# A change to a kernel

A Trainium2 kernel in raw Bass. Each change is traced through the code before it is run; then its result is given, and at the end why.

## The kernel

This version passes the check below. Parts that the changes do not touch are left out, as marked.

~~~python
from contextlib import ExitStack
import numpy as np
import concourse.bass as bass
from concourse import mybir
ALU = mybir.AluOpType
ACT = mybir.ActivationFunctionType
F32 = mybir.dt.float32
BF16 = mybir.dt.bfloat16
U32 = mybir.dt.uint32
I32 = mybir.dt.int32
AX_X = mybir.AxisListType.X
P = 128
D = 512
DC = D // P
SEQ = 512
NQ = 4
NH = 8
DH = 16
UT = 256
EPS = 1e-5
E = 16
K = 4
I = 192
IR = I - P
EARLY = 16
PARTS = 3
RW = 529
CW = D
TOK = D + E
ROWS = 6 * DH
MROWS = 2
MEM = 3
# ... lines 33 to 36 left out
def attention(nc, T, io, shared, keep, scratch):
    x, wq, wk, wv, memory, memory_norm, memory_weight, router_w, e_bias = io
    NU = T // UT
    ctx = ExitStack()
    def sb(name, shape, dt=F32):
        return ctx.enter_context(nc.sbuf_tensor(name, shape, dt))
    def sem(name):
        return ctx.enter_context(nc.semaphore(name))
    w_sb = sb("w_sb", [P, DC, D + 2 * P])
# ... lines 46 to 48 left out
    identb = sb("identb", [P, P], BF16)
    before = sb("before", [P, P], BF16)
# ... lines 51 to 57 stand in the diff
    mv = sb("mv", [P, 2, 2])
    rs = sb("rs", [P, 4, 2])
    qf = sb("qf", [P, NQ + 1, UT])
    rest = sb("rest", [P, NQ + 1, UT])
    parts = sb("parts", [P, NQ + 1, PARTS, UT], BF16)
    sg = sb("sg", [P, NQ, UT])
# ... lines 64 to 70 stand in the diff
    prob = sb("prob", [P, 4, NQ, SEQ])
    mx = sb("mx", [P, 2, 16])
    mb = sb("mb", [P, 2, 2, 16], BF16)
# ... lines 74 to 80 stand in the diff
    tokf = sb("tokf", [P, 2])
    xn2T = sb("xn2T", [P, DC, UT])
    stats2 = sb("stats2", [P, 2, 6])
    mv2 = sb("mv2", [P, 2, 2])
    rs2 = sb("rs2", [P, 4, 2])
    rt = sb("rt", [P, 3, 2, E])
# ... lines 87 to 89 left out
    mk = sb("mk", [P, 2, K, E])
    mw = sb("mw", [P, 2, K, E])
    mkb = sb("mkb", [P, 2, E], BF16)
    wk4 = sb("wk4", [P, 3, 2, K])
    rk = sb("rk", [P, 2, 2, E])
    slotf = sb("slotf", [P, 2, K])
    slot_now = sb("slot_now", [P, 2, K], U32)
# ... lines 97 to 99 left out
    ps_misc = ctx.enter_context(nc.psum_tensor("ps_misc", [P, SEQ], F32))
    misc_b = ps_misc[:, :].bitcast(BF16)
    identf, iota16, iotap, ebase, cnt, zero = (keep[k] for k in ("identf", "iota16", "iotap", "ebase", "cnt", "zero"))
    QK, XM, SUM, XN2, XS = (scratch[k] for k in ("QK", "XM", "SUM", "XN2", "XS"))
    X2 = SUM[0][0:T].rearrange("(u t p) d -> u t p d", t=2, p=P)
    s_w = sem("s_weights")
    s_ws = sem("s_shared_expert_weights")
    s_eb = sem("s_router_weights")
    s_const = sem("s_constants")
    s_cst = sem("s_constants_dve")
    s_cstp = sem("s_constants_pool")
    s_gate = sem("s_gate")
    s_x = sem("s_x_loaded")
    s_bn = sem("s_bn")
    s_mv = sem("s_mean_var")
    s_rst = sem("s_rstd_steps")
    s_rstd = sem("s_rstd")
    s_xn = sem("s_xn")
    s_xnTp = sem("s_xnT_in_psum")
    s_xnT = sem("s_xnT")
    s_proj = sem("s_proj_in_psum")
    s_qf = sem("s_qkv_in_sbuf")
    s_v = sem("s_v")
    s_eq = sem("s_exp_q")
# ... lines 124 to 129 stand in the diff
    s_rn = sem("s_mem_norm_steps")
    s_amp = sem("s_mem_in_psum")
    s_am = sem("s_mem_read")
    s_xa = sem("s_x_added")
    s_rl = sem("s_relu_q")
    s_xmst = sem("s_xm_stored")
# ... lines 136 to 145 left out
    s_vs = sem("s_vs")
# ... lines 147 to 149 left out
    s_rec = sem("s_o_reciprocal")
    s_o = sem("s_o")
# ... lines 152 to 158 stand in the diff
    s_bn2 = sem("s_bn2")
    s_mv2 = sem("s_mean_var2")
    s_rst2 = sem("s_rstd2_steps")
    s_rstd2 = sem("s_rstd2")
    s_xn2 = sem("s_xn2")
    s_xn2Tp = sem("s_xn2T_in_psum")
    s_xn2T = sem("s_xn2T")
    s_lg = sem("s_logits")
    s_el = sem("s_exp_logits")
    s_rt = sem("s_router_steps")
# ... lines 169 to 174 stand in the diff
    s_plg = sem("s_pool_gate")
    s_dvg = sem("s_dve_gate")
# ... lines 177 to 216 stand in the diff
    block = ctx.enter_context(nc.Block())
    @block.sync
    def _(sp):
        def wait(s, n):
            sp.wait_ge(s, n)
# ... lines 222 to 231 stand in the diff
            if k == 0:
                wait(s_qk, QK_DMAS * 2 * (b // 2) + 2 * QK_DMAS)
            src = QK[bass.ds(b, 1), k]
            q = src[:, 0:NQ].rearrange("o q r t -> (o r) q t")
            kk = src[:, NQ].rearrange("o r t -> (o r) t")
            for to, n in ((0, 3), (3, 2), (5, 1)):
                sp.dma_start(qs[to * DH:(to + n) * DH, k], q[0:n * DH]).then_inc(s_stage[k], 16)
            for to, part in enumerate((0, 0, 0, 1, 1, 2)):
                sp.dma_start(ks[to * DH:(to + 1) * DH, k], kk[part * DH:(part + 1) * DH]).then_inc(s_stage[k], 16)
        def max_rows(g, k):
            wait(s_mT, g + 1)
            for part in range(MROWS):
# ... lines 244 to 291 stand in the diff
        sp.dma_start(iotap[:], scratch["c_iotap"]).then_inc(s_const, 16)
        sp.dma_start(rest[:, 0, 0:P], scratch["c_before"]).then_inc(s_const, 16)
        sp.dma_start(gate[:, 0:1], memory_weight.partition_broadcast(P)).then_inc(s_const, 16)
        sp.dma_start(w_sb[:, :, 0:D], wq).then_inc(s_w, 16)
        sp.dma_start(w_sb[:, :, D:D + P], wk).then_inc(s_w, 16)
        sp.dma_start(w_sb[:, :, D + P:], wv).then_inc(s_w, 16)
        sp.dma_start(mem_sb[:, 0:P], memory).then_inc(s_w, 16)
        sp.dma_start(mem_sb[:, P:P + 1], memory_norm).then_inc(s_w, 16)
        sp.dma_start(rw_sb[:], router_w).then_inc(s_eb, 16)
        sp.dma_start(eb_sb[:], e_bias.partition_broadcast(P)).then_inc(s_eb, 16)
        sp.dma_start(ebase[:], scratch["c_ebase"]).then_inc(s_eb, 16)
        for k in ("sgu", "sdn", "sdnr"):
# ... lines 304 to 310 stand in the diff
            pool.wait_ge(s, n)
            pool.sem_inc(s_plg, 1)
        def copy(out, in_):
            return pool.tensor_scalar(out, in_, 1.0, 0.0, ALU.mult, ALU.add)
        pool.memset(zero[:], 0.0).then_inc(s_zero, 1)
        pool.memset(half[:], -0.5).then_inc(s_cstp, 1)
        pool.memset(vs[:], 0.0).then_inc(s_cstp, 1)
# ... lines 318 to 327 left out
        def rstd(u, mv_, rs_, ready, steps, done):
            wait(ready, 2 * u + 2)
            var = mv_[:, :, 1]
            pool.tensor_scalar(rs_[:, 0, :], var, 1.0, EPS, ALU.mult, ALU.add).then_inc(steps, 1)
            wait(steps, 5 * u + 1)
            pool.tensor_tensor(rs_[:, 1, :], rs_[:, 0, :], half[:], ALU.pow).then_inc(steps, 1)
            wait(steps, 5 * u + 2)
            pool.tensor_tensor(rs_[:, 2, :], rs_[:, 0, :], rs_[:, 1, :], ALU.mult).then_inc(steps, 1)
            wait(steps, 5 * u + 3)
            pool.tensor_tensor(rs_[:, 2, :], rs_[:, 2, :], rs_[:, 1, :], ALU.mult).then_inc(steps, 1)
            wait(steps, 5 * u + 4)
# ... lines 339 to 355 stand in the diff
            for h in range(NH):
# ... lines 357 to 389 stand in the diff
            for t in range(2):
                for j in range(K):
                    at = slot_now[:, t, j:j + 1]
# ... lines 393 to 412 stand in the diff
                        stage_v(b, k, g)
                    at(8 * k + p)
        clear_sums()
        phases(body, lambda: prologue(of_a), lambda: epilogue(of_c))
        pool.wait_ge(s_sct, (NU - 1) * 2 * K * 16)
        pool.wait_ge(s_clear, 16 * 3)
    @block.scalar
    def _(act):
# ... lines 421 to 462 stand in the diff
                               ACT.Copy).then_inc(s_xn2T, 1)
            def exp_logits():
# ... lines 465 to 473 stand in the diff
                    act.wait_ge(s_sc, n + 1)
                    if q == 0 and not (isinstance(g, int) and g < 3):
                        act.wait_ge(s_pv, 4 * g + s - 11)
                    act.activation(prob[:, s, q], ps_exp[:, q % 2], ACT.Exp, scale=SCALE).then_inc(s_exp, 1)
# ... lines 478 to 501 left out
    def _(dve):
# ... lines 503 to 521 left out
        dve.sem_inc(s_misc, 1)
        dve.wait_ge(s_w, 16 * 5)
        dve.tensor_scalar(mem_sb[:, 0:P], mem_sb[:, 0:P], gate[:, 1:2], None, ALU.mult).then_inc(s_memw, 1)
        def gated(s, n):
            dve.wait_ge(s, n)
            dve.sem_inc(s_dvg, 1)
        def stats_of(u, t, src, st, mv_, bn, done):
            dve.bn_stats(st[:, t], src).then_inc(bn, 1)
# ... lines 530 to 580 stand in the diff
                link(dve.tensor_tensor(rt[:, 2], rt[:, 1], eb_sb[:, :].unsqueeze(1).to_broadcast([P, 2, E]), ALU.add), 3)
            def best():
                for t in range(2):
                    link(dve.max(top8[:, t], rt[:, 2, t]), 4 + t)
                for t in range(2):
                    link(dve.max_index(idx8[:, t], top8[:, t], rt[:, 2, t]), 6 + t)
            def chosen():
                link(dve.tensor_copy(idxf[:], idx8[:, :, 0:K]), 8)
# ... lines 589 to 625 stand in the diff
                if not (isinstance(g, int) and g < 3):
                    dve.wait_ge(s_mTp, g - 2)
                dve.tensor_scalar(mb[:, j, 0], mx[:, j], -1.0, None, ALU.mult).then_inc(s_mh, 1)
                dve.wait_ge(s_mh, g)
                dve.scalar_tensor_tensor(mb[:, j, 1], mx[:, j], -1.0, mb[:, j, 0], ALU.mult, ALU.subtract).then_inc(s_mb, 1)
            def maxima(g, k, s, p):
                dve.wait_ge(s_maxp, 8 * g + 2 * s + p + 1)
                dve.tensor_reduce(mx[:, k % 2, 4 * s + 2 * p:4 * s + 2 * p + 2], ps_max[:, p], AX_X,
                                  ALU.max).then_inc(s_maxd, 1)
            def o_out(g, k):
                v = ps_misc[:, :].rearrange("p (n e) -> p n e", e=32)
                dve.wait_ge(s_otp, g - 2)
                dve.reciprocal(rec[:, :].unsqueeze(2), v[:, :, DH:DH + 1]).then_inc(s_rec, 1)
# ... lines 639 to 645 stand in the diff
                    for half_ in range(2):
                        p = 2 * s + half_
# ... lines 648 to 656 left out
    def _(pe):
        pe.wait_ge(s_const, 16 * 5)
        pe.wait_ge(s_cst, 5)
        last_use = []
# ... lines 661 to 663 left out
        def set_free(s, n):
            last_use[:] = [(s, n)]
        def transposes(src, t, ready, n, done):
            pe.wait_ge(ready, n)
            for i in range(DC):
# ... lines 669 to 682 stand in the diff
                                       w_sb[:, i, D + P:D + 2 * P], start=(i == 0), stop=(i == DC - 1))
                mm.then_inc(s_proj, 1)
                set_free(s_v, a + 1)
            def a_q(j, part):
                steps = [(q, i) for q in range(2) for i in range(DC)]
                if part == 0:
                    free_misc()
                for q, i in steps[(0, 3, 6)[part]:(3, 6, 8)[part]]:
                    o = (2 * j + q) * P
                    mm = pe.matmul(ps_misc[:, q * UT:(q + 1) * UT], w_sb[:, i, o:o + P], xnT[:, i], start=(i == 0),
                                   stop=(i == DC - 1))
                if part == 2:
                    mm.then_inc(s_proj, 1)
                    set_free(s_qf, 3 * a + (3, 2)[j])
            def a_k(part):
                if part == 0:
                    free_misc()
                    if isinstance(a, int) and a == 0:
                        pe.wait_ge(s_w, 16 * 5)
                    pe.wait_ge(s_xnT, 2 * a + 2)
                for i in (0, 1) if part == 0 else (2, 3):
                    mm = pe.matmul(ps_misc[:, 0:UT], w_sb[:, i, D:D + P], xnT[:, i], start=(i == 0), stop=(i == DC - 1))
                if part == 1:
                    mm.then_inc(s_proj, 1)
                    set_free(s_qf, 3 * a + 1)
            def a_mem(n):
                free_misc()
                if isinstance(a, int) and a == 0 and n == 0:
                    pe.wait_ge(s_memw, 1)
                pe.wait_ge(s_sig, a + 1)
                for i, (t, q) in enumerate(MEM_ROUNDS[n]):
                    mm = pe.matmul(ps_misc[:, i * (P + 1):(i + 1) * (P + 1)], sig[:, q, t * P:(t + 1) * P], mem_sb[:],
# ... lines 715 to 727 stand in the diff
                set_free(s_xn2T, 2 * c + t + 1)
            def c_logits():
                if isinstance(c, int) and c == 0:
# ... lines 731 to 739 left out
            def c_rank():
                free_misc()
                pe.wait_ge(s_mkb, c + 1)
                for to, terms in enumerate((((before, 0),), ((before, 1), (ones, 0)), ((ones, 0), (ones, 1)))):
                    for n, (m, t) in enumerate(terms):
                        mm = pe.matmul(ps_misc[:, to * E:(to + 1) * E], m[:], mkb[:, t], start=(n == 0),
# ... lines 746 to 756 stand in the diff
                if s == 0 and p == 0:
# ... lines 758 to 763 left out
            def scores(g, k, s, qs_):
                kk = (k + 2) % 4
# ... lines 766 to 795 left out
            for k, g in heads_of(b):
                for s in range(4):
                    for half_ in range(2):
# ... lines 799 to 811 left out
                        at(8 * k + p)
                        if p == 2 and runs(g, 1, NG + 1):
# ... lines 814 to 823 stand in the diff
    NT = T // P
    NR = NT * K + E
# ... lines 826 to 835 left out
    def sb(name, shape, dt=F32):
        return ctx.enter_context(nc.sbuf_tensor(name, shape, dt))
    def sem(name):
        return ctx.enter_context(nc.semaphore(name))
    identf, iota16, iotap, ebase, cnt, zero = (keep[k] for k in ("identf", "iota16", "iotap", "ebase", "cnt", "zero"))
    SUM, XN2, XS = (scratch[k] for k in ("SUM", "XN2", "XS"))
# ... lines 842 to 878 left out
    s_x = [sem(f"f_x_loaded{r}") for r in range(4)]
# ... lines 880 to 936 left out
        def wait(s, n):
            sp.wait_ge(s, n)
            sp.sem_inc(s_spg, 1)
        def load_x(pair):
            for i in range(2):
                if pair.kind == SHARED:
                    sp.dma_start(xt[:, pair.slot(i), 0:D], XN2[bass.ds(pair.t[i], 1)].rearrange("o p d -> (o p) d")).then_inc(
                        s_x[pair.slot(i)], 16)
                else:
                    row = sp.value_load(tab[0:1, 0, bass.ds(pair.j[i], 1)], min_val=0, max_val=ZERO_ROW)
                    sp.dma_start(xt[:, pair.slot(i)], XS[bass.ds(row, P)]).then_inc(s_x[pair.slot(i)], 16)
# ... lines 948 to 990 left out
        def wait(s, n):
            pool.wait_ge(s, n)
            pool.sem_inc(s_plg, 1)
# ... lines 994 to 1029 left out
        def body(before, pair, following, later):
            if before.exists and before.kind == ROUTED:
                add_rows(before)
# ... lines 1033 to 1082 left out
        def body(before, pair, following, later):
            silu(pair)
            if following.exists:
                x_out(following)
            if before.exists and not before.late:
                y_out(before)
            if before.exists and before.kind == SHARED and not before.late:
                store(before)
# ... lines 1091 to 1094 left out
        steps = [0]
# ... lines 1096 to 1176 left out
        def body(before, pair, following, later):
            if before.exists:
                hT_out(before)
            if pair.kind == ROUTED:
                weights(pair)
            hidden(pair)
            if pair.kind == ROUTED:
                tokens(pair)
            if before.exists and before.kind == ROUTED:
                add_at(before)
            if isinstance(pair.h, int) and pair.h < 3:
                (experts_of_tiles, onehots, tables)[pair.h]()
            if before.exists and before.late:
                late_sum(before)
# ... lines 1191 to 1240 left out
        def body(before, pair, following, later):
            if is_at(pair, H0):
                pe.wait_ge(s_tab, 1)
            e_before, e = experts(before), experts(pair)
            gate_up(pair, 0, e[0])
            if before.exists:
                transpose_h(before)
            gate_up(pair, 1, e[1])
            if following.exists:
                transpose_x(following)
            if before.exists:
                down(before, e_before)
# ... lines 1253 to 1261 left out
    NU = T // UT
# ... lines 1263 to 1272 left out
        keep = kept(nc, ctx, T)
# ... lines 1274 to 1292 left out
def kept(nc, ctx, T):
    def sb(name, shape, dt=F32):
        return ctx.enter_context(nc.sbuf_tensor(name, shape, dt))
    return {"identf": sb("identf", [P, P]), "iota16": sb("iota16", [P, E]), "iotap": sb("iotap", [P, 1]),
            "ebase": sb("ebase", [P, E]), "cnt": sb("cnt", [P, 1, E]), "zero": sb("zero", [P, RW]),
            "last_rows": sb("last_rows", [P, 2, RW]), "last_slots": sb("last_slots", [P, 2, K], U32),
            "sgu": sb("sgu_sb", [P, DC, 2 * I]), "sdn": sb("sdn_sb", [P, D]), "sdnr": sb("sdnr_sb", [P, D])}
def kernel(L0_attn_x, L0_attn_Wq, L0_attn_Wk, L0_attn_Wv, L0_attn_memory, L0_attn_memory_norm, L0_attn_memory_weight,
# ... lines 1301 to 1304 left out
    def chunks(w, rows=P):
# ... lines 1306 to 1308 left out
    B, S, _ = x.shape
    T = B * S
# ... lines 1311 to 1337 left out
~~~

## The check

Each version is built for the chip and then run in the instruction-level simulator with its race detector on. The run must end, and the outputs must be finite and agree with the reference within bounds. A version can fail by a data race, a semaphore race, a deadlock, NaN or inf, wrong values, a read of memory that it has not written, or a refusal by the build. The simulator fills memory that was never written with NaN and refuses most reads of bytes that still belong to an earlier tile.

## Change 1, to the kernel above

~~~diff
--- before.py
+++ after.py
@@ -51,7 +51,7 @@
     ones = sb("ones", [P, P], BF16)
     gate = sb("gate", [P, 4])
     half = sb("half", [P, 2])
-    x_sb = sb("x_sb", [P, 2, 2, D])
+    x_sb = sb("x_sb", [P, 3, 2, D])
     xn = sb("xn", [P, 2, D])
     xnT = sb("xnT", [P, DC, UT])
     stats = sb("stats", [P, 2, 6])
@@ -64,7 +64,7 @@
     sig = sb("sig", [P, NQ, UT])
     rn = sb("rn", [P, 2, MEM])
     am = sb("am", [P, 2, D])
-    v_all = sb("v_all", [P, T // P, P])
+    v_all = sb("v_all", [P, 12, P])
     qs = sb("qs", [P, 4, NQ, SEQ], BF16)
     ks = sb("ks", [P, 4, SEQ], BF16)
     vs = sb("vs", [P, 4, 4, 32])
@@ -74,7 +74,7 @@
     mT = sb("mT", [32, 2, P], BF16)
     oT = sb("oT", [P, SEQ])
     rec = sb("rec", [P, 16])
-    o_all = sb("o_all", [P, 8, 16, 4, DH])
+    o_all = sb("o_all", [P, 4, 16, 4, DH])
     xm_sb = sb("xm_sb", [P, 2, D])
     x2 = sb("x2", [P, 2, D])
     xn2 = sb("xn2", [P, 2, RW])
@@ -124,6 +124,7 @@
     s_eq1 = sem("s_exp_q_minus_1")
     s_sig = sem("s_sigma")
     s_split = sem("s_split_steps")
+    s_splitd = sem("s_split_steps_dve")
     s_parts = sem("s_parts")
     s_qk = sem("s_qk_stored")
     s_memw = sem("s_memory_weighted")
@@ -152,7 +153,8 @@
     s_misc = sem("s_misc_free")
     s_xml = sem("s_xm_loaded")
     s_x2 = sem("s_x2")
-    s_x2st = sem("s_x2_xn2_stored")
+    s_x2st = sem("s_x2_stored")
+    s_xn2st = sem("s_xn2_stored")
     s_zero = sem("s_zero_rows")
     s_clear = sem("s_sums_cleared")
     s_tok = sem("s_token_numbers")
@@ -169,6 +171,8 @@
     s_mkb = sem("s_chosen")
     s_rkp = sem("s_rank_in_psum")
     s_rt2 = sem("s_slot_steps")
+    s_wt = sem("s_weights_of_chosen")
+    s_rk = sem("s_ranks")
     s_slot = sem("s_slots")
     s_sct = sem("s_scattered")
     s_spg = sem("s_sp_gate")
@@ -177,40 +181,40 @@
     QK_DMAS = NH * 16
     STAGED = 9 * 16
     ROUTER = 13
-    SLOTS = 6
+    SLOTS = 7
     NB = NU
     def phases(body, first, last):
         first()
         for b in range(NB + 1):
-            body(b + 2 if b + 2 < NU else None, b, b - 3 if b >= 3 else None)
+            body(b)
         last()
     def heads_of(b):
         return [(k, 4 * b + k) for k in range(4)]
     PLACES = 32
-    APART_C = 13
+    APART_C = 12
     MEM_ROUNDS = [[(0, 0), (0, 1), (0, 2)], [(0, 3), (1, 0), (1, 1)], [(1, 2), (1, 3)]]
-    def schedule(of_a, of_next, of_c):
+    def schedule(of_a, of_c, b):
+        tables = [(of_c(c), by) for c, by in ((b - 3, 0), (b - 2, PLACES)) if c >= 0]
+        tables += [(of_a(a), by) for a, by in ((b + 2, 0), (b + 3, PLACES)) if a < NU]
         def at(place):
-            for table, p in ((of_a, place), (of_next, place - PLACES), (of_c, place)):
-                for task in table.get(p, []):
+            for table, by in tables:
+                for task in table.get(place - by, []):
                     task()
         return at
-    def next_of(a):
-        return None if a is None or (isinstance(a, int) and a == NU - 1) else a + 1
     def ends(tables):
-        for p in range(-PLACES, 4 * PLACES):
+        for p in range(-PLACES, 5 * PLACES):
             for table, by in tables:
                 for task in table.get(p - by, []):
                     task()
     def part(table, lo, hi):
         return {p: tasks for p, tasks in table.items() if lo <= p < hi}
     def prologue(of_a):
-        ends([(part(of_a(0), -PLACES, 23), 0), (part(of_a(1), -PLACES, 23), 28), (part(of_a(0), 23, PLACES), 22),
-              (part(of_a(1), 23, PLACES), 32), (part(of_a(2), -PLACES, 0), 80)])
+        ends([(part(of_a(0), -PLACES, 22), 0), (part(of_a(1), -PLACES, 22), 28), (part(of_a(0), 22, PLACES), 30),
+              (part(of_a(1), 22, PLACES), 40), (part(of_a(2), -PLACES, 0), 82)])
     def epilogue(of_c):
-        ends([(of_c(NU - 2), 0), (of_c(NU - 1), APART_C)])
+        ends([(part(of_c(NU - 2), 0, PLACES), 0), (of_c(NU - 1), APART_C)])
     def xn2_of(c):
-        return keep["last_rows"] if isinstance(c, int) and c == NU - 1 else xn2
+        return keep["last_rows"] if c == NU - 1 else xn2
     def runs(g, lo, hi):
         return lo <= g < hi if isinstance(g, int) else True
     NG = 4 * NB
@@ -222,10 +226,12 @@
             sp.sem_inc(s_spg, 1)
         def store_xm(a):
             wait(s_xa, a + 1)
-            sp.dma_start(XM[bass.ds(a, 1)].rearrange("o t p d -> (o p) t d"), am[:]).then_inc(s_xmst, 16)
+            sp.dma_start(XM[a].rearrange("t p d -> p t d"), am[:]).then_inc(s_xmst, 16)
         def load_x(a):
             rows = x.rearrange("(u t p) d -> p u t d", p=P, t=2)
-            sp.dma_start(x_sb[:, bass.ds(a % 2, 1)], rows[:, bass.ds(a, 1), :, :]).then_inc(s_x, 16)
+            if a >= 3:
+                wait(s_xa, a - 2)
+            sp.dma_start(x_sb[:, a % 3], rows[:, a]).then_inc(s_x, 16)
         def stage_head(b, k, g):
             if not (isinstance(g, int) and g < 4):
                 wait(s_sc, 16 * g - 48)
@@ -244,48 +250,45 @@
                 sp.dma_start(qs[ROWS + part:ROWS + part + 1, k].rearrange("p q (s j) -> p (q s) j", j=P),
                              mT[16 * part:16 * part + 16, k % 2]).then_inc(s_mrow[k], 16)
         def load_xm(c):
-            if not (isinstance(c, int) and c == 0):
+            if c > 0:
                 wait(s_x2, 2 * c)
             wait(s_xmst, 16 * c + 16)
-            sp.dma_start(xm_sb[:], XM[bass.ds(c, 1)].rearrange("o t p d -> (o p) t d")).then_inc(s_xml, 16)
-        def next_x(a):
-            if next_of(a) is not None:
-                if not (isinstance(a, int) and a == 0):
-                    wait(s_xa, a)
-                load_x(a + 1)
+            sp.dma_start(xm_sb[:], XM[c].rearrange("t p d -> p t d")).then_inc(s_xml, 16)
         def store_x2(c):
             wait(s_x2, 2 * c + 2)
-            sp.dma_start(X2[bass.ds(c, 1)].rearrange("o t p d -> (o p) t d"), x2[:]).then_inc(s_x2st, 16)
+            sp.dma_start(X2[c].rearrange("t p d -> p t d"), x2[:]).then_inc(s_x2st, 16)
         def store_xn2(c):
             wait(s_xn2, 2 * c + 2)
-            sp.dma_start(XN2[bass.ds(c, 1)].rearrange("o t p d -> (o p) t d"), xn2_of(c)[:, :, 0:D]).then_inc(s_x2st, 16)
-        def body(a, b, c):
+            sp.dma_start(XN2[c].rearrange("t p d -> p t d"), xn2_of(c)[:, :, 0:D]).then_inc(s_xn2st, 16)
+        def body(b):
             for k, g in heads_of(b):
                 if runs(g, 0, NG):
                     stage_head(b, k, g)
                 if runs(g, 2, NG + 2):
                     max_rows(g - 2, (k + 2) % 4)
-                if k == 0 and c is not None:
-                    load_xm(c)
+                if k == 0 and b == 0:
+                    load_x(3)
+                    store_xm(0)
+                if k == 0 and b >= 3:
+                    store_x2(b - 3)
                 if k == 1:
-                    next_x(a)
-                    if a is not None:
-                        store_xm(a - 1)
-                    elif isinstance(b, int) and b == NB - 2:
-                        store_xm(NU - 1)
-                if k == 2 and c is not None:
-                    store_x2(c)
-                if k == 3 and c is not None:
-                    store_xn2(c)
+                    if b + 4 < NU:
+                        load_x(b + 4)
+                    if b + 1 < NU:
+                        store_xm(b + 1)
+                    if b >= 2:
+                        load_xm(b - 2)
+                    if b >= 3:
+                        store_xn2(b - 3)
         def first():
-            next_x(0)
-            next_x(1)
-            store_xm(0)
+            load_x(1)
+            load_x(2)
         def last():
-            for c in (NU - 2, NU - 1):
-                load_xm(c)
-                store_x2(c)
-                store_xn2(c)
+            store_x2(NU - 2)
+            load_xm(NU - 1)
+            store_xn2(NU - 2)
+            store_x2(NU - 1)
+            store_xn2(NU - 1)
         load_x(0)
         sp.dma_start(identf[:], scratch["c_identf"]).then_inc(s_const, 16)
         sp.dma_start(iota16[:], scratch["c_iota16"]).then_inc(s_const, 16)
@@ -304,7 +307,8 @@
             sp.dma_start(keep[k][:], shared[k]).then_inc(s_ws, 16)
         phases(body, first, last)
         sp.wait_ge(s_ws, 48)
-        sp.wait_ge(s_x2st, 32 * NU)
+        sp.wait_ge(s_x2st, 16 * NU)
+        sp.wait_ge(s_xn2st, 16 * NU)
     @block.gpsimd
     def _(pool):
         def wait(s, n):
@@ -339,17 +343,32 @@
             pool.tensor_scalar(rs_[:, 2, :], rs_[:, 2, :], -0.5, 1.5, ALU.mult, ALU.add).then_inc(steps, 1)
             wait(steps, 5 * u + 5)
             pool.tensor_tensor(rs_[:, 3, :], rs_[:, 1, :], rs_[:, 2, :], ALU.mult).then_inc(done, 1)
+        def norm(a, t):
+            if a > 0:
+                wait(s_xnTp, 2 * a)
+            wait(s_rstd, a + 1)
+            pool.tensor_scalar(xn[:, t], x_sb[:, a % 3, t], mv[:, t, 0:1], rs[:, 3, t:t + 1], ALU.subtract,
+                               ALU.mult).then_inc(s_xn, 1)
+        def norm2(c, t):
+            if 0 < c < NU - 1:
+                wait(s_sct, 2 * K * 16 * c)
+                wait(s_xn2st, 16 * c)
+                wait(s_xn2Tp, 2 * c)
+            wait(s_rstd2, c + 1)
+            pool.tensor_scalar(xn2_of(c)[:, t, 0:D], x2[:, t], mv2[:, t, 0:1], rs2[:, 3, t:t + 1], ALU.subtract,
+                               ALU.mult).then_inc(s_xn2, 1)
         def split(a, chunk):
             wait(s_qf, 3 * a + 2 + chunk)
-            if chunk == 0 and not (isinstance(a, int) and a == 0):
+            if chunk == 0 and a > 0:
                 wait(s_qk, QK_DMAS * a)
+            steps = 3 * (a if a < 2 else 2 * a - 2 + chunk)
             of = slice(2, NQ + 1) if chunk == 0 else slice(0, 2)
             copy(parts[:, of, 0], qf[:, of]).then_inc(s_split, 1)
-            wait(s_split, 6 * a + 3 * chunk + 1)
+            wait(s_split, steps + 1)
             pool.tensor_tensor(rest[:, of], qf[:, of], parts[:, of, 0], ALU.subtract).then_inc(s_split, 1)
-            wait(s_split, 6 * a + 3 * chunk + 2)
+            wait(s_split, steps + 2)
             copy(parts[:, of, 1], rest[:, of]).then_inc(s_split, 1)
-            wait(s_split, 6 * a + 3 * chunk + 3)
+            wait(s_split, steps + 3)
             pool.tensor_tensor(parts[:, of, 2], rest[:, of], parts[:, of, 1], ALU.subtract).then_inc(s_parts, 1)
         def store_split(a):
             wait(s_parts, 2 * a + 2)
@@ -357,33 +376,49 @@
                 dst = QK[bass.ds(2 * (a // 2) + h // 4, 1), h % 4].rearrange("o q (s d) t -> (o d) (q s) t", d=DH)
                 pool.dma_start(dst[:, :, bass.ds((a % 2) * UT, UT)],
                                parts[h * DH:(h + 1) * DH].rearrange("p q s t -> p (q s) t")).then_inc(s_qk, 16)
-        def elu(a):
-            wait(s_eq1, a + 1)
-            wait(s_rl, a + 1)
-            pool.tensor_tensor(sig[:], sig[:], sg[:], ALU.subtract).then_inc(s_sig, 1)
+        def elu(a, j):
+            wait(s_eq1, 2 * a + (2, 1)[j])
+            wait(s_rl, 2 * a + (2, 1)[j])
+            of = slice(2 * j, 2 * j + 2)
+            pool.tensor_tensor(sig[:, of], sig[:, of], sg[:, of], ALU.subtract).then_inc(s_sig, 1)
         def add_x(a):
             wait(s_am, MEM * a + MEM)
-            pool.tensor_tensor(am[:], am[:], x_sb[:, bass.ds(a % 2, 1)].rearrange("p o t d -> p (o t) d"),
-                               ALU.add).then_inc(s_xa, 1)
-        def residual(c, t):
+            pool.tensor_tensor(am[:], am[:], x_sb[:, a % 3], ALU.add).then_inc(s_xa, 1)
+        def residual(c):
             wait(s_xml, 16 * c + 16)
             wait(s_o, 8 * (c // 2) + 8)
-            if not (isinstance(c, int) and c == 0):
-                wait(s_x2st, 32 * c)
-            for hf in range(2):
-                ring = (2 * (c // 2) + hf) % 8
-                o = o_all[:, bass.ds(ring, 1), bass.ds((2 * (c % 2) + t) * NQ, NQ)].rearrange("p r q h d -> p (r q) (h d)")
-                x4 = x2[:, t].rearrange("p (q v f) -> p q v f", q=NQ, v=2)[:, :, hf]
-                m4 = xm_sb[:, t].rearrange("p (q v f) -> p q v f", q=NQ, v=2)[:, :, hf]
-                last = pool.tensor_tensor(x4, o, m4, ALU.add)
-            last.then_inc(s_x2, 1)
+            if c > 0:
+                wait(s_x2st, 16 * c)
+            for t in range(2):
+                for hf in range(2):
+                    o = o_all[:, (2 * (c // 2) + hf) % 4, (2 * (c % 2) + t) * NQ:(2 * (c % 2) + t + 1) * NQ].rearrange(
+                        "p q h d -> p q (h d)")
+                    x4 = x2[:, t].rearrange("p (q v f) -> p q v f", q=NQ, v=2)[:, :, hf]
+                    m4 = xm_sb[:, t].rearrange("p (q v f) -> p q v f", q=NQ, v=2)[:, :, hf]
+                    last = pool.tensor_tensor(x4, o, m4, ALU.add)
+                last.then_inc(s_x2, 1)
         def stage_v(b, k, g):
-            if not (isinstance(g, int) and g < 4):
+            if g >= 4:
                 wait(s_pv, 4 * g - 12)
             if k == 0:
                 wait(s_v, 2 * (b // 2) + 2)
-            src = v_all[:, bass.ds((b // 2) * 4, 4), bass.ds((b % 2) * 4 * DH + k * DH, DH)]
-            pool.tensor_copy(vs[:, k, :, 0:DH], src).then_inc(s_vs, 1)
+            at = 4 * (b // 2 % 3)
+            of = (b % 2) * 4 * DH + k * DH
+            pool.tensor_copy(vs[:, k, :, 0:DH], v_all[:, at:at + 4, of:of + DH]).then_inc(s_vs, 1)
+        def slots(c):
+            wait(s_wt, c + 1)
+            def link(ins, n):
+                ins.then_inc(s_rt2, 1)
+                wait(s_rt2, SLOTS * c + n)
+            pool.tensor_tensor(xn2_of(c)[:, :, CW:CW + E], rt[:, 2], wk4[:, 2, :, 0:1].to_broadcast([P, 2, E]), ALU.mult)
+            link(pool.tensor_tensor(rk[:, 1], rk[:, 0], ebase[:, :].unsqueeze(1).to_broadcast([P, 2, E]), ALU.add), 1)
+            link(pool.tensor_tensor(mw[:], mk[:], rk[:, 1].unsqueeze(2).to_broadcast([P, 2, K, E]), ALU.mult), 2)
+            for n, w in enumerate((8, 4, 2)):
+                link(pool.tensor_tensor(mw[:, :, :, 0:w], mw[:, :, :, 0:w], mw[:, :, :, w:2 * w], ALU.add), 3 + n)
+            link(pool.tensor_tensor(slotf[:].unsqueeze(3), mw[:, :, :, 0:1], mw[:, :, :, 1:2], ALU.add), 6)
+            link(pool.tensor_scalar(tokf[:], tokf[:], float(UT), None, ALU.add), 7)
+            pool.tensor_scalar(xn2_of(c)[:, :, TOK:TOK + 1].bitcast(U32), tokf[:, :].unsqueeze(2), -float(UT), None, ALU.add)
+            pool.tensor_copy((keep["last_slots"] if c == NU - 1 else slot_now)[:], slotf[:]).then_inc(s_slot, 1)
         def scatter(c):
             wait(s_slot, c + 1)
             wait(s_xn2, 2 * c + 2)
@@ -393,20 +428,20 @@
                     pool.indirect_dma_start(XS, bass.IndirectOffsetOnAxis(ap=at, axis=0), xn2_of(c)[:, t],
                                              None).then_inc(s_sct, 16)
         def of_a(a):
-            if a is None:
-                return {}
-            return {-23: [lambda: rstd(a, mv, rs, s_mv, s_rst, s_rstd)],
-                    10: [lambda: split(a, 0)], 16: [lambda: split(a, 1)], 20: [lambda: elu(a), lambda: store_split(a)],
-                    31: [lambda: add_x(a)]}
+            of = {-24: [lambda: rstd(a, mv, rs, s_mv, s_rst, s_rstd)], 10: [lambda: split(a, 0)], 14: [lambda: elu(a, 1)],
+                  18: [lambda: store_split(a)], 21: [lambda: elu(a, 0)], 31: [lambda: add_x(a)]}
+            if a >= 2:
+                of[-23] = [lambda: norm(a, 0), lambda: norm(a, 1)]
+                of[16] = [lambda: split(a, 1)]
+            return of
         def of_c(c):
-            if c is None:
-                return {}
-            of = {3: [lambda: residual(c, 0), lambda: residual(c, 1)], 8: [lambda: rstd(c, mv2, rs2, s_mv2, s_rst2, s_rstd2)]}
-            if not (isinstance(c, int) and c == NU - 1):
-                of[29] = [lambda: scatter(c)]
+            of = {-10: [lambda: residual(c)], -1: [lambda: rstd(c, mv2, rs2, s_mv2, s_rst2, s_rstd2)],
+                  0: [lambda: norm2(c, 0), lambda: norm2(c, 1)], 23: [lambda: slots(c)]}
+            if c < NU - 1:
+                of[24] = [lambda: scatter(c)]
             return of
-        def body(a, b, c):
-            at = schedule(of_a(a), of_a(next_of(a)), of_c(c))
+        def body(b):
+            at = schedule(of_a, of_c, b)
             for k, g in heads_of(b):
                 for p in range(8):
                     if p == 1 and runs(g, 0, NG):
@@ -421,42 +456,43 @@
         act.wait_ge(s_const, 16 * 5)
         act.activation(gate[:, 1:2], gate[:, 0:1], ACT.Exp, scale=-1.0).then_inc(s_gate, 1)
         def of_a(a):
-            if a is None:
-                return {}
             def xnT_out(t):
                 act.wait_ge(s_xnTp, 2 * a + t + 1)
                 act.activation(xnT[:, :, t * P:(t + 1) * P], ps_misc[:, :].rearrange("p (c t) -> p c t", c=DC),
                                ACT.Copy).then_inc(s_xnT, 1)
             def v_out():
-                act.wait_ge(s_proj, 4 * a + 3)
-                act.activation(v_all[:, bass.ds(2 * a, 2)], ps_misc[:, 0:UT].rearrange("p (t f) -> p t f", t=2),
+                act.wait_ge(s_proj, 4 * a + 1)
+                if a >= 6:
+                    act.wait_ge(s_vs, 8 * (a // 2 - 2))
+                at = 2 * (a % 6)
+                act.activation(v_all[:, at:at + 2], ps_misc[:, 0:UT].rearrange("p (t f) -> p t f", t=2),
                                ACT.Copy, scale=gate[:, 3:4]).then_inc(s_v, 1)
+            def k_out():
+                act.wait_ge(s_proj, 4 * a + 2)
+                if a > 0:
+                    act.wait_ge(s_parts, 2 * a)
+                act.activation(qf[:, NQ], ps_misc[:, 0:UT], ACT.Copy).then_inc(s_qf, 1)
             def q_out(j):
-                act.wait_ge(s_proj, 4 * a + (4, 2)[j])
+                act.wait_ge(s_proj, 4 * a + (4, 3)[j])
                 act.activation(qf[:, 2 * j:2 * j + 2], ps_misc[:, :].rearrange("p (q t) -> p q t", q=2),
                                ACT.Copy).then_inc(s_qf, 1)
-            def k_out():
-                act.wait_ge(s_proj, 4 * a + 1)
-                if not (isinstance(a, int) and a == 0):
-                    act.wait_ge(s_parts, 2 * a)
-                act.activation(qf[:, NQ], ps_misc[:, 0:UT], ACT.Copy).then_inc(s_qf, 1)
-            def exp_q():
-                act.wait_ge(s_qf, 3 * a + 3)
-                if not (isinstance(a, int) and a == 0):
-                    act.wait_ge(s_sig, a)
-                act.activation(sg[:], qf[:, 0:NQ], ACT.Exp).then_inc(s_eq, 1)
-            def below():
-                act.wait_ge(s_eq, a + 1)
-                act.activation(sg[:], sg[:], ACT.Relu, bias=1.0, scale=-1.0).then_inc(s_eq1, 1)
-            def relu_q():
-                if not (isinstance(a, int) and a == 0):
+            def exp_q(j):
+                act.wait_ge(s_qf, 3 * a + (3, 2)[j])
+                if a > 0:
+                    act.wait_ge(s_sig, 2 * a)
+                act.activation(sg[:, 2 * j:2 * j + 2], qf[:, 2 * j:2 * j + 2], ACT.Exp).then_inc(s_eq, 1)
+            def below(j):
+                act.wait_ge(s_eq, 2 * a + (2, 1)[j])
+                act.activation(sg[:, 2 * j:2 * j + 2], sg[:, 2 * j:2 * j + 2], ACT.Relu, bias=1.0,
+                               scale=-1.0).then_inc(s_eq1, 1)
+            def relu_q(j):
+                if a > 0:
                     act.wait_ge(s_amp, MEM * a)
-                act.activation(sig[:], qf[:, 0:NQ], ACT.Relu).then_inc(s_rl, 1)
-            return {-12: [lambda: xnT_out(0)], -11: [lambda: xnT_out(1)], 1: [k_out], 7: [lambda: q_out(1)], 9: [v_out],
-                    15: [lambda: q_out(0)], 17: [exp_q], 18: [below], 20: [relu_q]}
+                act.activation(sig[:, 2 * j:2 * j + 2], qf[:, 2 * j:2 * j + 2], ACT.Relu).then_inc(s_rl, 1)
+            return {-12: [lambda: xnT_out(0)], -11: [lambda: xnT_out(1)], -3: [v_out], 1: [k_out], 7: [lambda: q_out(1)],
+                    8: [lambda: exp_q(1)], 9: [lambda: below(1)], 13: [lambda: relu_q(1)], 15: [lambda: q_out(0)],
+                    16: [lambda: exp_q(0)], 20: [lambda: below(0)], 21: [lambda: relu_q(0)]}
         def of_c(c):
-            if c is None:
-                return {}
             def xn2T_out(t):
                 act.wait_ge(s_xn2Tp, 2 * c + t + 1)
                 act.activation(xn2T[:, :, t * P:(t + 1) * P], ps_misc[:, :].rearrange("p (c t) -> p c t", c=DC),
@@ -465,9 +501,9 @@
                 act.wait_ge(s_lg, c + 1)
                 act.activation(rt[:, 0], ps_misc[:, 0:2 * E].rearrange("p (t e) -> p t e", t=2), ACT.Exp,
                                scale=-1.0).then_inc(s_el, 1)
-            return {12: [lambda: xn2T_out(0)], 16: [lambda: xn2T_out(1)], 17: [exp_logits]}
-        def body(a, b, c):
-            at = schedule(of_a(a), of_a(next_of(a)), of_c(c))
+            return {4: [lambda: xn2T_out(0)], 8: [lambda: xn2T_out(1)], 9: [exp_logits]}
+        def body(b):
+            at = schedule(of_a, of_c, b)
             def exps(g, s, qs_):
                 for q in qs_:
                     n = 16 * g + 4 * s + q - 32
@@ -530,51 +566,56 @@
             gated(bn, 2 * u + t + 1)
             dve.bn_aggr(mv_[:, t], st[:, t]).then_inc(done, 1)
         def of_a(a):
-            if a is None:
-                return {}
-            def x_of(t):
-                return x_sb[:, bass.ds(a % 2, 1), t].rearrange("p o d -> p (o d)")
             def a_stats(t):
                 gated(s_x, 16 * a + 16)
-                stats_of(a, t, x_of(t), stats, mv, s_bn, s_mv)
+                stats_of(a, t, x_sb[:, a % 3, t], stats, mv, s_bn, s_mv)
             def a_norm(t):
                 dve.wait_ge(s_rstd, a + 1)
-                if not (isinstance(a, int) and a == 0):
+                if a > 0:
                     dve.wait_ge(s_xnTp, 2 * a)
-                dve.tensor_scalar(xn[:, t], x_of(t), mv[:, t, 0:1], rs[:, 3, t:t + 1], ALU.subtract, ALU.mult).then_inc(s_xn, 1)
+                dve.tensor_scalar(xn[:, t], x_sb[:, a % 3, t], mv[:, t, 0:1], rs[:, 3, t:t + 1], ALU.subtract,
+                                  ALU.mult).then_inc(s_xn, 1)
+            def a_split():
+                def link(ins, n):
+                    ins.then_inc(s_splitd, 1)
+                    gated(s_splitd, 3 * a + n)
+                gated(s_qf, 3 * a + 3)
+                if a > 0:
+                    gated(s_qk, QK_DMAS * a)
+                link(dve.tensor_copy(parts[:, 0:2, 0], qf[:, 0:2]), 1)
+                link(dve.tensor_tensor(rest[:, 0:2], qf[:, 0:2], parts[:, 0:2, 0], ALU.subtract), 2)
+                link(dve.tensor_copy(parts[:, 0:2, 1], rest[:, 0:2]), 3)
+                dve.tensor_tensor(parts[:, 0:2, 2], rest[:, 0:2], parts[:, 0:2, 1], ALU.subtract).then_inc(s_parts, 1)
             def mem_out(n):
                 pieces = MEM_ROUNDS[n]
                 dve.wait_ge(s_amp, MEM * a + n + 1)
                 sums_ = ps_misc[:, 0:len(pieces) * (P + 1)].rearrange("p (i f) -> p i f", f=P + 1)
                 dve.reciprocal(rn[:, n % 2, 0:len(pieces)].unsqueeze(2), sums_[:, :, P:P + 1]).then_inc(s_rn, 1)
                 dve.wait_ge(s_rn, MEM * a + n + 1)
-                if n == 0 and not (isinstance(a, int) and a == 0):
+                if n == 0 and a > 0:
                     dve.wait_ge(s_xmst, 16 * a)
                 to = am[:, :, :].rearrange("p t d -> p (t d)")[:, n * MEM * P:(n * MEM + len(pieces)) * P]
                 dve.tensor_tensor(to.rearrange("p (i f) -> p i f", f=P), sums_[:, :, 0:P],
                                   rn[:, n % 2, 0:len(pieces)].unsqueeze(2).to_broadcast([P, len(pieces), P]),
                                   ALU.mult).then_inc(s_am, 1)
-            return {-24: [lambda: a_stats(0)], -23: [lambda: a_stats(1)], -19: [lambda: a_norm(0)], -18: [lambda: a_norm(1)],
-                    23: [lambda: mem_out(0)], 29: [lambda: mem_out(1)], 30: [lambda: mem_out(2)]}
+            of = {-27: [lambda: a_stats(0)], -26: [lambda: a_stats(1)],
+                  23: [lambda: mem_out(0)], 28: [lambda: mem_out(1)], 30: [lambda: mem_out(2)]}
+            if a < 2:
+                of[-23] = [lambda: a_norm(0), lambda: a_norm(1)]
+                of[16] = [a_split]
+            return of
         def of_c(c):
-            if c is None:
-                return {}
             def c_stats(t):
                 gated(s_x2, 2 * c + t + 1)
                 stats_of(c, t, x2[:, t], stats2, mv2, s_bn2, s_mv2)
-            def c_norm(t):
-                if not (isinstance(c, int) and c in (0, NU - 1)):
-                    dve.wait_ge(s_sct, 2 * K * 16 * c)
-                    dve.wait_ge(s_xn2Tp, 2 * c)
-                dve.wait_ge(s_rstd2, c + 1)
-                dve.tensor_scalar(xn2_of(c)[:, t, 0:D], x2[:, t], mv2[:, t, 0:1], rs2[:, 3, t:t + 1], ALU.subtract,
-                                  ALU.mult).then_inc(s_xn2, 1)
             def link(ins, n):
                 ins.then_inc(s_rt, 1)
                 gated(s_rt, ROUTER * c + n)
             def router():
-                if isinstance(c, int) and c == 0:
+                if c == 0:
                     dve.wait_ge(s_eb, 48)
+                else:
+                    gated(s_slot, c)
                 dve.wait_ge(s_el, c + 1)
                 link(dve.tensor_scalar(rt[:, 2], rt[:, 0], 1.0, None, ALU.add), 1)
                 link(dve.reciprocal(rt[:, 1], rt[:, 2]), 2)
@@ -589,37 +630,23 @@
                 link(dve.tensor_tensor(mk[:], iota16[:, 0:E].unsqueeze(1).unsqueeze(1).to_broadcast([P, 2, K, E]),
                                        idxf[:, :, :].unsqueeze(3).to_broadcast([P, 2, K, E]), ALU.is_equal), 9)
                 dve.tensor_reduce(mkb[:], mk[:, :, :, :].rearrange("p t k e -> p t e k"), AX_X, ALU.max).then_inc(s_mkb, 1)
+            def ranks_of():
+                dve.wait_ge(s_rkp, c + 1)
+                ranks = ps_misc[:, 0:3 * E].rearrange("p (t e) -> p t e", e=E)
+                dve.tensor_tensor(rk[:, 0], ranks[:, 0:2], cnt[:, 0].unsqueeze(1).to_broadcast([P, 2, E]),
+                                  ALU.add).then_inc(s_rk, 1)
+                dve.wait_ge(s_rk, c + 1)
+                dve.tensor_tensor(cnt[:, 0], ranks[:, 2], cnt[:, 0], ALU.add).then_inc(s_misc, 1)
             def weights():
                 link(dve.tensor_tensor(rt[:, 2], mkb[:], rt[:, 1], ALU.mult), 10)
                 link(dve.tensor_reduce(wk4[:, 0, :, 0:1], rt[:, 2], AX_X, ALU.add), 11)
                 link(dve.tensor_scalar(wk4[:, 1, :, 0:1], wk4[:, 0, :, 0:1], 1e-20, None, ALU.add), 12)
-                dve.tensor_scalar(tokf[:], tokf[:], float(UT), None, ALU.add).then_inc(s_rt, 1)
-                dve.wait_ge(s_rt, ROUTER * c + 13)
-            def link2(ins, n):
-                ins.then_inc(s_rt2, 1)
-                dve.wait_ge(s_rt2, SLOTS * c + n)
-            def ranks_of():
-                dve.wait_ge(s_rkp, c + 1)
-                ranks = ps_misc[:, 0:3 * E].rearrange("p (t e) -> p t e", e=E)
-                link2(dve.tensor_tensor(rk[:, 0], ranks[:, 0:2], cnt[:, 0].unsqueeze(1).to_broadcast([P, 2, E]), ALU.add), 1)
-                dve.tensor_tensor(cnt[:, 0], ranks[:, 2], cnt[:, 0], ALU.add).then_inc(s_misc, 1)
-            def slots():
-                link2(dve.reciprocal(wk4[:, 2, :, 0:1], wk4[:, 1, :, 0:1]), 2)
-                link2(dve.tensor_tensor(xn2_of(c)[:, :, CW:CW + E], rt[:, 2], wk4[:, 2, :, 0:1].to_broadcast([P, 2, E]),
-                                        ALU.mult), 3)
-                link2(dve.tensor_tensor(rk[:, 1], rk[:, 0], ebase[:, :].unsqueeze(1).to_broadcast([P, 2, E]), ALU.add), 4)
-                link2(dve.tensor_tensor(mw[:], mk[:], rk[:, 1].unsqueeze(2).to_broadcast([P, 2, K, E]), ALU.mult), 5)
-                link2(dve.tensor_reduce(slotf[:], mw[:], AX_X, ALU.add), 6)
-                last = isinstance(c, int) and c == NU - 1
-                if not (last or isinstance(c, int) and c == 0):
-                    dve.wait_ge(s_sct, 2 * K * 16 * c)
-                dve.tensor_scalar(xn2_of(c)[:, :, TOK:TOK + 1].bitcast(U32), tokf[:, :].unsqueeze(2), -float(UT), None, ALU.add)
-                dve.tensor_copy((keep["last_slots"] if last else slot_now)[:], slotf[:]).then_inc(s_slot, 1)
-            return {6: [lambda: c_stats(0)], 7: [lambda: c_stats(1)],
-                    10: [lambda: c_norm(0)], 12: [lambda: c_norm(1)], 18: [router], 21: [best], 22: [chosen],
-                    25: [ranks_of], 26: [weights], 28: [slots]}
-        def body(a, b, c):
-            at = schedule(of_a(a), of_a(next_of(a)), of_c(c))
+                link(dve.reciprocal(wk4[:, 2, :, 0:1], wk4[:, 1, :, 0:1]), 13)
+                dve.sem_inc(s_wt, 1)
+            return {-4: [lambda: c_stats(0)], -3: [lambda: c_stats(1)], 12: [router], 13: [best], 14: [chosen],
+                    17: [ranks_of], 20: [weights]}
+        def body(b):
+            at = schedule(of_a, of_c, b)
             def split_max(g, k):
                 dve.wait_ge(s_maxd, 8 * g)
                 j = (k + 1) % 2
@@ -639,7 +666,9 @@
                 dve.wait_ge(s_rec, g - 2)
                 kk = (k + 1) % 4
                 bb = b if k == 3 else b - 1
-                dve.tensor_tensor(o_all[:, bass.ds(bb % 8, 1), :, kk].rearrange("p r n d -> p (r n) d"), v[:, :, 0:DH],
+                if bb >= 4:
+                    gated(s_x2, 4 * (bb // 2) - 4)
+                dve.tensor_tensor(o_all[:, bb % 4, :, kk], v[:, :, 0:DH],
                                   rec[:, :].unsqueeze(2).to_broadcast([P, 16, DH]), ALU.mult).then_inc(s_o, 1)
             for k, g in heads_of(b):
                 for s in range(4):
@@ -669,14 +698,15 @@
                 mm = pe.transpose(ps_misc[:, i * P:(i + 1) * P], src[:, t, i * P:(i + 1) * P], identf[:])
             mm.then_inc(done, 1)
         def of_a(a):
-            if a is None:
-                return {}
             def a_T(t):
                 free_misc()
                 transposes(xn, t, s_xn, 2 * a + t + 1, s_xnTp)
                 set_free(s_xnT, 2 * a + t + 1)
             def a_v():
                 free_misc()
+                if a == 0:
+                    pe.wait_ge(s_w, 16 * 5)
+                pe.wait_ge(s_xnT, 2 * a + 2)
                 for t in range(2):
                     for i in range(DC):
                         mm = pe.matmul(ps_misc[:, t * P:(t + 1) * P], xnT[:, i, t * P:(t + 1) * P],
@@ -715,13 +745,11 @@
                                    start=True, stop=True)
                 mm.then_inc(s_amp, 1)
                 set_free(s_am, MEM * a + n + 1)
-            return {-12: [lambda: a_T(0)], -11: [lambda: a_T(1)], -1: [lambda: a_k(0)], 1: [lambda: a_k(1)],
-                    5: [lambda: a_q(1, 0)], 6: [lambda: a_q(1, 1)], 7: [lambda: a_q(1, 2)], 9: [a_v],
+            return {-12: [lambda: a_T(0)], -11: [lambda: a_T(1)], -3: [a_v], -1: [lambda: a_k(0)], 1: [lambda: a_k(1)],
+                    5: [lambda: a_q(1, 0)], 6: [lambda: a_q(1, 1)], 7: [lambda: a_q(1, 2)],
                     13: [lambda: a_q(0, 0)], 14: [lambda: a_q(0, 1)], 15: [lambda: a_q(0, 2)],
-                    23: [lambda: a_mem(0)], 29: [lambda: a_mem(1)], 30: [lambda: a_mem(2)]}
+                    23: [lambda: a_mem(0)], 28: [lambda: a_mem(1)], 30: [lambda: a_mem(2)]}
         def of_c(c):
-            if c is None:
-                return {}
             def c_T(t):
                 free_misc()
                 transposes(xn2_of(c), t, s_xn2, 2 * c + t + 1, s_xn2Tp)
@@ -746,11 +774,9 @@
                                        stop=(n == len(terms) - 1))
                 mm.then_inc(s_rkp, 1)
                 set_free(s_misc, c + 2)
-            return {12: [lambda: c_T(0)], 16: [lambda: c_T(1)], 17: [c_logits], 25: [c_rank]}
-        def body(a, b, c):
-            last_use[:] = ([(s_xnT, 2 * a + 2)] if a is not None else []) + [(s_am, MEM * (NU if a is None else a))] + (
-                [(s_misc, c + 1)] if c is not None else [])
-            at = schedule(of_a(a), of_a(next_of(a)), of_c(c))
+            return {4: [lambda: c_T(0)], 8: [lambda: c_T(1)], 9: [c_logits], 17: [c_rank]}
+        def body(b):
+            at = schedule(of_a, of_c, b)
             def scores_for_max(g, k, s, p):
                 if not (isinstance(g, int) and 8 * g + 2 * s + p < 2):
                     pe.wait_ge(s_maxd, 8 * g + 2 * s + p - 1)
@@ -814,10 +840,7 @@
                             max_T(g, k)
                         if p == 3 and runs(g, 3, NG + 3):
                             o_T(g)
-        def last():
-            last_use[:] = [(s_misc, NU - 1)]
-            epilogue(of_c)
-        phases(body, lambda: prologue(of_a), last)
+        phases(body, lambda: prologue(of_a), lambda: epilogue(of_c))
     ctx.close()
 def feed_forward(nc, T, io, keep, scratch, out):
     wts_w, dnr_w = io
~~~

### Trace

**Step 1. The diff in order.**
- Buffers: `x_sb` goes to three slots, `v_all` to a ring of 12 rows, `o_all` to a ring of 4. New semaphores are `s_splitd`, `s_xn2st`, `s_wt`, `s_rk`; `SLOTS` becomes 7.
- `phases`, `schedule`, `ends`, `prologue`, `epilogue`: new places. In the prologue, tile 0's late part moves from +22 to +30, tile 1's late part from +32 to +40, the split point from 23 to 22, and tile 2's head from +80 to +82.
- SP: load and store order, and x2 and xn2 stores counted apart.
- Pool: gains `norm` (a >= 2), `norm2` and `slots`; `elu` comes in two halves.
- ACT: `v_out` moves first; `exp_q`, `below`, `relu_q` come in halves; ring waits are added.
- DVE: gains `a_split` (a < 2) and an `o_all` wait; the slot work leaves.
- PE: `a_v` moves first, `a_mem(1)` moves to 28, and C tasks move earlier.

**Step 2. Space.** `o_all` per partition falls from 8·16·4·16·4 = 32768 to 16384 bytes. `x_sb` rises from 8192 to 12288. `v_all` is 12·128·4 = 6144. T is not printed, but the total falls whatever T/P is.

**Step 3. Does the x ring protect its readers?** `load_x(a)` waits `s_xa >= a - 2`, so `add_x(a-3)` has finished in slot a%3. For a = 3 that is `s_xa >= 1`. Statistics and normalisation of tile a-3 feed that chain, so they precede it.

**Step 4. Do the v and o rings hold?** `v_out(6)` waits `s_vs >= 8*(3-2) = 8`, the eight heads of pair 0, whose rows 0..3 it begins to overwrite. `o_out` at bb = 4 waits `s_x2 >= 4`, both residuals of tiles 0 and 1. These run in bodies 2 and 3, before body 4. Both counts agree with the increments.

**Step 5. Can DVE overwrite `mv` while Pool's `norm` reads it?** `a_stats(a)` has no direct wait on `norm(a-1)`. In steady state DVE passed `mem_out(2)` of tile a-2 at place 30 of the preceding body. That waits `s_amp`, incremented by PE after `a_T(a-1)` (places 20, 21), which waited on `s_xn`. For a = 3 the prologue puts `a_mem(2)` of tile 1 at 70, ahead of `a_T(2)`, so that chain is missing. DVE's `maxima` waits in body 0 on `s_maxp`, which PE raises only after its whole prologue, appear to supply the order; the loop placing them is partly left out.

**Step 6. Split counts.** Pool increments `s_split` three times per split. Tiles 0 and 1 use bases 0 and 3; tile 2 uses 6 and 9, giving `3*(2a-2+chunk)`. DVE's `s_splitd` uses 3a+n. `s_parts` gets one increment from each engine for a < 2, and every printed wait asks for the full even count.

**Step 7. `slots` on Pool.** `dve.sem_inc(s_wt, 1)` follows `gated(s_rt, 13c+13)` and the `s_rk` wait, so `mk`, `rk[:, 0]`, `rt[:, 2]` and `wk4` have landed. The reverse direction is closed by `gated(s_slot, c)` in `router`. Link numbers 1 to 7 match `SLOTS = 7`. The operands are all in SBUF, so Pool may read them.

**Step 8. Projection counts.** PE's order per tile is v, k, q1, q0. ACT waits 4a+1, 4a+2, 4a+3, 4a+4 respectively. `set_free(s_qf, 3 * a + (3, 2)[j])` still matches k, q1, q0.

**Step 9. `s_sig`.** `elu(a, j)` now increments it twice per tile, and `exp_q` waits 2a accordingly. The unchanged `a_mem` still has `pe.wait_ge(s_sig, a + 1)`. For tile 1 that means 2, already reached by tile 0's two halves. Tile 1's `a_mem` reads `sig[:, q]` for all q, including q = 0 and 1 written by `elu(1, 0)`. In the prologue at place 63 its other wait is for `s_am`, which does not include that half. This is an unordered read, if execution gets there.

**Step 10. Does the prologue get there? ACT's wait on `s_amp`.** Tile 1's early keys are shifted by 28, tile 0's late keys by 30.

ACT for tile 1: `q_out(1)` 7+28 = 35, `exp_q(1)` 36, `below(1)` 37, `relu_q(1)` 13+28 = 41, `q_out(0)` 15+28 = 43.

PE: tile 1's `a_q(0, ...)` at 41, 42, 43; tile 0's `a_mem` at 23+30 = 53, 58, 60.

`relu_q(1)` for a = 1 executes `act.wait_ge(s_amp, MEM * a)`, that is `s_amp >= 3`. The printed increment of `s_amp` is `mm.then_inc(s_amp, 1)` in `a_mem`; three need tile 0's three rounds, places 53 to 60.

**Step 11. Can PE reach those rounds while ACT stands at 41?** `exp_q(1)` at 36 passes, since `s_sig >= 2` comes from Pool's places 14 and 21. PE's `a_q(0, 0)` at 41 needs `s_qf >= 5`, given by ACT's place 35, so PE runs through 43. It then records `set_free(s_qf, 3 * a + (3, 2)[j])` = 6.

At 53 `a_mem(0)` begins with `free_misc()`, so it must see `s_qf >= 6` before reusing the `ps_misc` bank. The body of `free_misc` is left out, but `last_use[:] = [(s, n)]` is what it has to wait on. The sixth increment is ACT's `q_out(0)` at 43, queued behind `relu_q(1)` at 41. ACT runs its stream in order; the Trainium skill calls its queue strict FIFO, so 43 cannot pass the wait.

ACT waits for PE's place 60, and PE's place 53 waits for ACT's place 43. That is a cycle.

**Step 12. Could anything break the cycle?** No other printed line increments `s_amp` or `s_qf`. Before the change `relu_q` of tile 1 stood at 20+28 = 48, behind `q_out(0)` at 43, and `a_mem` of tile 0 at 45, 51, 52 needed nothing on ACT past that `q_out(0)`, so no cycle existed. Moving `relu_q(1)` ahead of `q_out(0)` created it.

**Step 13. Weighing.** The cycle of steps 10 and 11 follows from program order on every schedule and lies in the prologue, before any body. The stale `s_sig` count in step 9 is a real missing order. For tile 0 it is masked, because `s_qf >= 6` would imply `exp_q`'s `s_sig >= 2`; it first bites at tile 1, after the point where execution stops. The forecast is a deadlock between ACT and PE, with the other engines then stalling behind them.

Verdict before the run: it deadlocks (chance of passing: 4 in 100).

### Result

The version failed with a semaphore race.

~~~text
SemaphoreRace: DVE (I-7543) waits for semaphore $107 s_x_loaded >= 32, which can be met by SP (I-69) (incremented it to 32) and also by SP (I-70) (incremented it to 48): on hardware the wait may pass after either.
~~~

## Trying a fix

DVE's wait for `s_x_loaded >= 32` is `a_stats(1)`. I-69 and I-70 are very likely `load_x(1)` and `load_x(2)`, which the new `first()` issues back to back, raising `s_x` to 32 and 48. Nothing orders load 2 after that wait or after load 1's increments, so its increments can fill the count early. Loads 3 and 4 repeat this: `s_xa >= 2` does not cover `a_stats(3)`. Ordering must hold between successive loads, so `load_x` itself waits for `16 * a`, covering every pair without new semaphores. The faults of steps 9 to 11 would still stand behind this one: `a_mem` needs `s_sig >= 2 * a + 2`, and tile 0's memory rounds must precede ACT's place 41. Offset 9 puts them at 32, 37 and 39, between the projection groups.

~~~diff
--- before.py
+++ after.py
@@ -210,5 +210,5 @@
         return {p: tasks for p, tasks in table.items() if lo <= p < hi}
     def prologue(of_a):
-        ends([(part(of_a(0), -PLACES, 22), 0), (part(of_a(1), -PLACES, 22), 28), (part(of_a(0), 22, PLACES), 30),
+        ends([(part(of_a(0), -PLACES, 22), 0), (part(of_a(1), -PLACES, 22), 28), (part(of_a(0), 22, PLACES), 9),
               (part(of_a(1), 22, PLACES), 40), (part(of_a(2), -PLACES, 0), 82)])
     def epilogue(of_c):
@@ -230,4 +230,6 @@
         def load_x(a):
             rows = x.rearrange("(u t p) d -> p u t d", p=P, t=2)
+            if a > 0:
+                wait(s_x, 16 * a)
             if a >= 3:
                 wait(s_xa, a - 2)
@@ -740,5 +742,5 @@
                 if isinstance(a, int) and a == 0 and n == 0:
                     pe.wait_ge(s_memw, 1)
-                pe.wait_ge(s_sig, a + 1)
+                pe.wait_ge(s_sig, 2 * a + 2)
                 for i, (t, q) in enumerate(MEM_ROUNDS[n]):
                     mm = pe.matmul(ps_misc[:, i * (P + 1):(i + 1) * (P + 1)], sig[:, q, t * P:(t + 1) * P], mem_sb[:],
~~~

Each load now follows all increments that earlier `s_x` waits counted, and a load's own wait needs only DMAs already issued. Tile 0's rounds at 32, 37 and 39 miss tile 1's projection places 27 to 29, 33 to 35 and 41 to 43, and need only earlier ACT and DVE places. The doubled `s_sig` count matches Pool's place 21. No space is added. The main risk is another fault in the large change, in left-out lines or in later bodies. Chance of passing: 62 in 100.

The patched version failed with a data race.

~~~text
RaceCondition: Single-core race (core 0)
WRITE(x2) without proper synchronization with prior op READ(x2) which is Pool instruction #864, but this WRITE is only synchronized with Pool instructions through #863.
Prior Instruction I-3983 :  PL TensorScalarPtr out=[dt.float32@xn2_set+529:[[1058, 128], [1, 512]]] in=[dt.float32@x2_set+512:[[1024, 128], [1, 512]], dt.float32@mv2_set+2:[[4, 128], [1, 1]], dt.float32@rs2_set+7:[[8, 128], [1, 1]]] op0=AluOpType.subtract reverse0=False op1=AluOpType.mult reverse1=False apply_transpose=False is_tensor_scalar_addr=False is_scalar_tensor_tensor=False is_tensor_tensor_scan=False negate_second_output=False  update:S[s_xn2]++1
[cut]
~~~

### A second try, on top of the first

The first try's fault is gone: the message reports no semaphore race, and a fault further on now shows. The printed reader, I-3983 (Pool instruction #864), writes `xn2` at offset 529 from `x2` at 512, so it is `norm2(c, 1)`. The writer's text is cut; the only printed writer of `x2` is `residual`, so it is the next tile's. Change 1 moved this read from DVE to Pool, and `residual(c)` waits only for `s_xml`, `s_o` and `s_x2st`, none of which follows `norm2(c-1, 1)`. Queue order alone is not accepted, and the known order ends at #863. Two `s_xn2` increments per tile make `2 * c` the count covering both reads. The wait also orders `s_x2`, hence `c_stats(c)` rewriting `mv2` and `rstd` rewriting `rs2`, after that `norm2`.

~~~diff
--- before.py
+++ after.py
@@ -391,4 +391,5 @@
             wait(s_o, 8 * (c // 2) + 8)
             if c > 0:
+                wait(s_xn2, 2 * c)
                 wait(s_x2st, 16 * c)
             for t in range(2):
~~~

`norm2(c-1)` stands at place 0 of the body in which `residual(c)` stands at place 22, and in the epilogue at place 0 against 2, so the awaited increments always come earlier in Pool's stream and no cycle arises. No increment or buffer changes. The same wait closes the reuse of `mv2` and `rs2`. The remaining risk is a later fault in `slots`, the rings of 12 and 4, or the epilogue. Chance of passing: 72 in 100.

The patched version passed the check.

The run confirms the order that each printed message lacked; the patched version was not run on a chip. The patch cures both faults, but each x load waits for the one before, giving up overlap of loads into different slots. The offset 9 and the `s_sig` count were never tested alone. Three statements need correction. The first cause says "Ordering must hold between successive loads", which is stricter than the rule: load 2 ordered after DVE's wait would also do. The first forecast says the rounds "need only earlier ACT and DVE places": they also need Pool's `elu`, through `s_sig`. The second cause says of the three waits "none of which follows" `norm2(c-1, 1)`: for even `c`, the new `s_o` count likely does, through PE's place 8. This rests partly on left-out lines. For odd `c` the count was already reached.

## Why change 1 failed

First fault: the starting kernel issued load 2 only after `wait(s_xa, a)`, that is `s_xa >= 1`. DVE's tile-1 statistics stood at place 4, before tile 0's `mem_out` at 45 that feeds `add_x(0)`, so that wait had passed by then. The rule is in the message and in the Trainium skill's DMA page: two in-flight DMAs sharing a semaphore can fill the count, seen on trn2 as stale reads.

Second fault: a compute write needs a wait or an explicit drain that follows every earlier read of its bytes, and the check holds Pool to this even against its own reads. By the GPSIMD page of the Trainium skill, each Q7 core finishes its share of one instruction before it starts the next, and these two use the same partitions, so on a chip the printed pair would likely have kept its order without the added wait. Before the change, `residual` waited `s_x2st >= 32 * c`. That total included the xn2 store, which follows both normalisations. Change 1 counted the stores apart and kept only the x2 half in `residual`, so the order went with it.

On a chip, DVE's statistics of tile 1 could read rows of `x_sb` that have not landed.

The trace in hindsight. Step 3 fell short. What it says of slot reuse holds, but it asked only whether `load_x(a)` overwrites a slot too early, and never whether the readers' count identifies their load. No step visited `gated(s_x, 16 * a + 16)`.

Step 1 noted the x2 and xn2 stores "counted apart", and no step asked what the joint count had protected. Step 5 made that kind of check for `mv` and `norm`, but nothing did so for `x2` and `norm2`.

The ranking in step 13 also failed. Tile 1's statistics stand at -27 + 28 = 1, ahead of the cycle's place 41.

The cycle of steps 10 and 11 follows from the printed order if the left-out `free_misc` waits on `last_use`, and is likely real, but no run showed it. The patched version lacks it: tile 0's `a_mem` rounds stand at 32, 37 and 39, ahead of `relu_q(1)` at 41. The short `s_sig` count of step 9 is mended there too, and that fault was not run either.

To carry over. When a change deepens a load ring and drops the wait between successive DMA loads, check whether those loads share a completion semaphore: a wait for the earlier one's count can be filled by the later one's increments, unless those are ordered after that wait or after the increments that it counts. When it splits a shared count in two, ask of each waiter which half it still needs.
